# A change to a kernel

A Trainium2 kernel in raw Bass for eight cores. Each change is traced through the code before it is run; then its result is given, and at the end why.

## The inputs

From the reference program:

~~~python
kernel_name = 'mk_conv_preact_d2_conv_nchw128_67c502'
_drawn_inputs = setup_inputs
def setup_inputs(seed: int = 0):
    np.random.seed(seed)
    _w = jnp.asarray
    def _rec_inputs():
        import jax
        import jax.numpy as jnp
        _gk = jax.random.key(seed)
        x = -0.000125 + 0.9999 * jax.random.normal(jax.random.fold_in(_gk, 1), (16, 128, 128, 128), jnp.float32)
        return x
    x = _rec_inputs()
    def _L0_conv_setup():
        import jax, jax.numpy as jnp
        import numpy as np
        key = jax.random.key(seed)
        k1, k2 = jax.random.split(key)
        x = jax.random.normal(k1, (16, 128, 128, 128), dtype=jnp.float32)
        weight = jax.random.normal(k2, (128, 128, 3, 3), dtype=jnp.float32)
        return {'x': x, 'weight': weight}
    _L0_conv_all = _L0_conv_setup()
    _L0_conv_in = {k: v for k, v in _L0_conv_all.items() if k in ('weight', )}
    del _L0_conv_all
    def _L1_conv_setup():
        import jax, jax.numpy as jnp
        import numpy as np
        key = jax.random.key(seed)
        k1, k2 = jax.random.split(key)
        z_e = jax.random.normal(k1, (32, 128, 64, 64), dtype=jnp.float32)
        embedding = jax.random.normal(k2, (512, 128), dtype=jnp.float32)
        return {'z_e': z_e, 'embedding': embedding}
    _L1_conv_all = _L1_conv_setup()
    _L1_conv_in = {k: v for k, v in _L1_conv_all.items() if k in ('embedding', )}
    del _L1_conv_all
    return {
        "x": x,
        "L0_conv_weight": _L0_conv_in["weight"],
        "L1_conv_embedding": _L1_conv_in["embedding"],
    }
def setup_inputs(seed=0):
    import zlib
    import numpy as np
    out = dict(_drawn_inputs(seed))
    spreads = {}
    factors = {}
    for name, (base, spread) in spreads.items():
        noise = np.random.default_rng([zlib.crc32(name.encode()), seed]).standard_normal(out[name].shape)
        drawn = base * np.exp(spread * noise) if base else spread * noise
        out[name] = jnp.asarray(drawn.astype(out[name].dtype))
    for name, factor in factors.items():
        out[name] = (out[name] * factor).astype(out[name].dtype)
    return out
~~~

## The kernel

This version passes the check below. Parts that the changes do not touch are left out, as marked.

~~~python
from contextlib import ExitStack
import numpy as np
import concourse.bass as bass
from concourse import mybir
F32 = mybir.dt.float32
F16 = mybir.dt.float16
I32 = mybir.dt.int32
U32 = mybir.dt.uint32
ALU = mybir.AluOpType
ACT = mybir.ActivationFunctionType
AX = mybir.AxisListType
P = 128
CORES = 8
IMGS, H, W = 16 // CORES, 128, 128
CODES = 512
BLOCKS = CODES // P
TAPS = 9
SEGS = 4
KW = 3
# ... lines 20 to 22 left out
CH = ROWS * W
TILES = CH // P
CPI = H // ROWS
PPI = CPI // 2
PAIRS = IMGS * PPI
HALO = 2
GROUP = 4
EPS = 1e-5
SLOTS = 2 * TILES
ADDS = (6, 4)
L_VQ = PPI + 2
L_OUT = L_VQ + 1
L_BN = PPI + 1
RING = PAIRS
EARLY = PPI + 2
LOADS = 4
ACT_PAIRS = tuple(range(0, PPI - 2, 2))
BN_PAIRS = [tuple(p for p in range(PPI) if m > 0 or p not in ACT_PAIRS) for m in range(IMGS)]
ACT_SHARE = len(ACT_PAIRS) / PPI
CODE_BUFFERS = 4
PLACES = 4
SCORE_BANKS = 3
SUM_BANKS = 3
FIRST_SUM = 2 * (PAIRS + 1 - L_OUT)
ALL_TILES = PAIRS * SLOTS
ZS = 64.0
WS = 256.0
C_ID, C_GRP = 0, P
C_ALL = 2 * P
SU_EMAX = 3
# ... lines 53 to 72 stand in the diff
    return ADDS[0] * min(p, PPI) + ADDS[1] * max(p - PPI, 0) + n
def constants():
    c = np.zeros((P, C_ALL), np.float32)
    c[:, C_ID:C_ID + P] = np.eye(P)
    c[:, C_GRP:C_GRP + P] = np.kron(np.eye(P // GROUP), np.full((GROUP, GROUP), 1.0 / GROUP))
    return c
def walk(step):
    stages = (("build", -1, PAIRS - 1), ("conv", 0, PAIRS), ("end", 1, PAIRS + 1), ("zb", -1, PAIRS - 2),
              ("vq", L_VQ, PAIRS + L_VQ), ("vq_next", L_VQ - 1, PAIRS + L_VQ - 1),
              ("out", L_OUT, PAIRS + L_OUT), ("out_late", L_OUT + 1, PAIRS + L_OUT + 1))
    for t in range(-1, PAIRS + L_OUT + 1):
        step(t, {stage for stage, lo, hi in stages if lo <= t < hi})
def tile_of(t, j):
    return SLOTS * (t - L_VQ) + j
def program(nc, x, weight, embedding, const, out):
    ctx = ExitStack()
    with ctx:
        def sb(name, shape, dt=F32):
            return ctx.enter_context(nc.sbuf_tensor(name, shape, dt))
        def pb(name, shape, dt=F32):
            return ctx.enter_context(nc.psum_tensor(name, shape, dt))
        def sem(name):
            return ctx.enter_context(nc.semaphore(name))
# ... lines 96 to 101 stand in the diff
        eR = sb("eR", [P, 2, BLOCKS, P], F16)
        code_bias = sb("code_bias", [P, CODES])
        zb = [sb(f"zb{k}", [P, 2 * COUPLES + HALO, W + HALO]) for k in range(2)]
        t32 = [sb(f"t32{k}", [P, COUPLES, W + HALO]) for k in range(2)]
        th = sb("th", [P, 2, SEGS, COUPLES, W + HALO], F16)
        junk = sb("junk", [P, 2 * CH], mybir.dt.bfloat16)
        z32v = sb("z32v", [P, CH])
        zv = [sb(f"zv{h}", [P, 2, CH], F16) for h in range(2)]
        scores = [sb(f"scores{q}", [P, CODES]) for q in range(TILES)]
        best = [sb(f"best{q}", [P, 8]) for q in range(TILES)]
        place = [sb(f"place{n}", [P, TILES, 8], U32) for n in range(PLACES)]
        codes = [sb(f"codes{n}", [P, TILES, P]) for n in range(CODE_BUFFERS)]
# ... lines 114 to 120 stand in the diff
        small = sb("small", [P, 16])
        conv_scale = small[:, 0:1]
        code_scale = small[:, 1:2]
        neg_conv_scale = small[:, 3:4]
        conv_unscale = sb("conv_unscale", [P, 1])[:, :]
        def scratch(slot, shape):
            n = int(np.prod(shape))
            names = "abc"[:len(shape)]
            flat = ring[:, slot:slot + 2].rearrange("p s c e w -> p (s c e w)")[:, 0:n]
            return flat.rearrange(f"p ({' '.join(names)}) -> p {' '.join(names)}",
                                  **{k: v for k, v in zip(names[1:], shape[1:])})
# ... lines 132 to 136 left out
        e_nat = sb("e_nat", [P, BLOCKS, P])[:, :, :]
        e_sc = sb("e_sc", [P, BLOCKS, P])[:, :, :]
        diag = sb("diag", [P, BLOCKS, P])[:, :, :]
        ones = sb("ones", [P, P])[:, :]
        ps_m = [pb(f"ps_m{s}", [P, CH]) for s in range(SEGS)]
        ps_score = [pb(f"ps_score{k}", [P, CODES]) for k in range(SCORE_BANKS)]
        ps_code = pb("ps_code", [P, CH])
        ps_t16 = [ps[:, 0:P // 2].bitcast(F16) for ps in ps_score[1:3]]
        loaded = [sem(f"loaded{n}") for n in range(LOADS)]
        bn_done = sem("bn_done")
        mix_done = sem("mix_done")
        gathered = [sem(f"gathered{n}") for n in range(CODE_BUFFERS)]
        stored = [sem(f"stored{h}") for h in range(2)]
        stat_done = [None, sem("stat1_done"), sem("stat2_done")]
        zb_done = sem("zb_done")
        t32_done = sem("t32_done")
        thi_done = sem("thi_done")
        th_done = [sem(f"th_done{s}") for s in range(SEGS)]
        seg_done = sem("seg_done")
        x1_done = sem("x1_done")
        x_kept = sem("x_kept")
        m1_done = sem("m1_done")
# ... lines 159 to 164 stand in the diff
        score_done = sem("score_done")
        best_done = sem("best_done")
        place_done = sem("place_done")
        code_done = sem("code_done")
        out_done = sem("out_done")
# ... lines 170 to 175 stand in the diff
        su_pe = sem("su_pe")
        su_pool = sem("su_pool")
        codes_dve = sem("codes_dve")
        codes_pe = sem("codes_pe")
        xp = x.rearrange("b c (k r) w -> c b k (r w)", r=2 * ROWS)
        ov = out.rearrange("b c (k r) w -> c b k (r w)", r=2 * ROWS)
        def pixels(pair):
            return ring[:, pair % RING, :, :, :].rearrange("p c e w -> p (c e w)")
        def slot(pair, h):
            return pixels(pair)[:, h * CH:(h + 1) * CH]
        def rows(pair, e):
            return ring[:, pair % RING, :, e, :]
        def seg_input(p, s):
            i, j, op = ((1, 2, ALU.add), (2, 1, ALU.subtract), (0, 2, ALU.subtract), (3, 1, ALU.subtract))[s]
# ... lines 190 to 192 left out
        def kept_scaled(p):
            return p >= PPI
        def begun_by_pe(y):
            return y == 0
        def couples(ps):
            return ps[:, :].rearrange("p (k w) -> p k w", w=W)
        def sum_bank(y):
            return ps_m[1 + y % SUM_BANKS][:, :] if y >= FIRST_SUM else ps_code[:, :]
        def gn_bank(gn):
            return ps_m[0] if gn == (2, IMGS - 1) else ps_code
        def wait_loaded(eng, p):
            eng.wait_ge(loaded[p % LOADS], 16 * (p // LOADS + 1))
        def wait_gathered(eng, c):
            eng.wait_ge(gathered[c % CODE_BUFFERS], 16 * TILES * (c // CODE_BUFFERS + 1))
        def transform(eng, p, s):
# ... lines 208 to 211 left out
            elif p >= 1:
# ... lines 213 to 215 left out
        def lo(eng, p, s):
            eng.wait_ge(thi_done, SEGS * p + s + 1)
            eng.tensor_tensor(th[:, 1, s, :, :], t32[s % 2][:, :, :], th[:, 0, s, :, :],
                              ALU.subtract).then_inc(th_done[s], 1)
        def lo_vq(eng, p, h):
            eng.wait_ge(zhv_done, 2 * p + h + 1)
            eng.tensor_tensor(zv[h][:, 1, :], z32v[:, :], zv[h][:, 0, :], ALU.subtract).then_inc(zv_done, 1)
# ... lines 223 to 226 left out
        def _(sp):
            sp.dma_start(cst[:, :], const).then_inc(in_const, 16)
# ... lines 229 to 231 left out
            def load(p):
                if p >= LOADS:
                    sp.wait_ge(loaded[p % LOADS], 16 * (p // LOADS))
                sp.dma_start(pixels(p), xp[:, p // PPI, p % PPI, :]).then_inc(loaded[p % LOADS], 16)
            def store(p):
                sp.wait_ge(out_done, 2 * (p + 1))
                if p >= 2:
                    sp.wait_ge(stored[p % 2], 16 * (p // 2))
                sp.dma_start(ov[:, p // PPI, p % PPI, :], pixels(p)).then_inc(stored[p % 2], 16)
            for p in range(EARLY):
                load(p)
            sp.wait_ge(su_dve, SU_DONE)
            for p in range(EARLY, PAIRS):
                load(p)
            for p in range(PAIRS):
                store(p)
            for n in range(2):
                sp.wait_ge(stored[n], 16 * (PAIRS // 2))
# ... lines 250 to 264 stand in the diff
                if n == 0 and p % PPI == 0:
                    act.wait_ge(shift2_done, p // PPI + 1)
                if p > 0 or n == 1:
                    act.wait_ge(stat_done[2], 2 * p + n)
                else:
                    act.wait_ge(stat_done[1], 2 * len(ACT_PAIRS))
                nc.scalar.activation(junk[:, :], pixels(p), (ACT.Identity, ACT.Square)[n],
                                     bias=neg_shift2[p // PPI][:, :], accum_out=stat[2][:, n, p, :],
                                     scale=conv_scale if kept_scaled(p) else 1.0
                                     ).then_inc(stat_done[2], 1)
            def scalars(k, m):
                return dict(bias=gn_ab[k][m][:, 1:2], scale=gn_ab[k][m][:, 0:1])
            def z_conv(p):
                m, first = p // PPI, p % PPI == 0
                if first:
                    act.wait_ge(gn_ready[1], m + 1)
# ... lines 281 to 284 left out
                if first:
                    last = ring[:, (p + PPI - 1) % RING, COUPLES - 1, :, :]
# ... lines 287 to 290 left out
                if p > 0:
                    act.wait_ge(zb_done, 3 * p + 1)
                    nc.scalar.activation(zb[p % 2][:, HALO:, HALO:],
                                         pixels(p).rearrange("p (r w) -> p r w", w=W), ACT.Identity,
                                         **scalars(1, m)).then_inc(zb_done, 1)
                act.wait_ge(zb_done, 3 * p + 2)
                r0 = 0 if first else HALO
                nc.scalar.copy(zb[p % 2][:, r0:, 0:HALO], zb[p % 2][:, r0:, W:]).then_inc(zb_done, 1)
            def hi(p, s):
                n = SEGS * p + s
                act.wait_ge(t32_done, n + 1)
                if p >= 1:
                    act.wait_ge(seg_done, n - SEGS + 1)
                nc.scalar.copy(th[:, 0, s, :, :], t32[s % 2][:, :, :]).then_inc(thi_done, 1)
# ... lines 305 to 310 stand in the diff
                nc.scalar.activation(z32v[:, :], slot(p, h), ACT.Identity, bias=gn_ab[2][m][:, 1:2],
                                     scale=gn_ab[2][m][:, unit:unit + 1]).then_inc(z32v_done, 1)
            def hi_vq(p, h):
                c = 2 * p + h
                if c >= 2:
                    act.wait_ge(score_done, TILES * (c - 1))
                act.wait_ge(z32v_done, c + 1)
                nc.scalar.copy(zv[h][:, 0, :], z32v[:, :]).then_inc(zhv_done, 1)
            def keep_x(p, e):
                act.wait_ge(x1_done, adds(p - 1, 3 + e if kept_scaled(p - 1) else 5 + e))
                nc.scalar.mul(couples(ps_m[2 + e]), rows(p, e), conv_unscale).then_inc(x_kept, 1)
            def keep_m1(p):
# ... lines 323 to 325 left out
                nc.scalar.copy(m1[:, :, :], couples(ps_m[0])).then_inc(m1_done, 1)
            def begin_sum(y):
                if y < FIRST_SUM:
                    act.wait_ge(out_done, y)
                elif y < FIRST_SUM + SUM_BANKS:
                    act.wait_ge(x1_done, adds(PAIRS))
                else:
                    act.wait_ge(out_done, y - SUM_BANKS + 1)
                nc.scalar.mul(sum_bank(y), slot(y // 2, y % 2),
                              conv_scale if kept_scaled(y // 2) else 1.0).then_inc(sum_begun, 1)
            def keep_sum(y):
# ... lines 337 to 343 stand in the diff
                    if j == 1 and "out_late" in on:
                        keep_sum(2 * (t - 1 - L_OUT) + 1)
                    if j == 1 and "conv" in on and kept_scaled(t):
                        keep_x(t, 1)
                    if j == 2 and "conv" in on and kept_scaled(t):
                        keep_m1(t)
                    if j == 7 and "build" in on and kept_scaled(t + 1):
                        keep_x(t + 1, 0)
                    if j in (1, 3) and "end" in on:
                        stats2(t - 1, j // 2)
                    if j in (3, 7) and "out" in on and not begun_by_pe(2 * (t - L_OUT) + j // 4):
                        begin_sum(2 * (t - L_OUT) + j // 4)
                    if j in (2, 3, 5, 7) and "build" in on:
                        hi(t + 1, {2: 0, 3: 1, 5: 2, 7: 3}[j])
                    if j == (7 if t == -1 else 4) and "zb" in on:
                        z_conv(t + 2)
                    if gn_now("root", t, j) is not None:
# ... lines 361 to 374 stand in the diff
                stats1(p)
            gn_root((1, 0))
            walk(step)
        @block.gpsimd
        def _(pool):
            pool.wait_ge(su_dve, SU_EMAX)
            nc.gpsimd.partition_all_reduce(small[:, 9:10], small[:, 8:9], P,
                                           bass.bass_isa.ReduceOp.max).then_inc(su_pool, 1)
            def gather(i):
                c, q = i // TILES, i % TILES
                pool.wait_ge(place_done, i + 1)
                if c >= CODE_BUFFERS and q == 0:
                    pool.wait_ge(code_done, c - CODE_BUFFERS + 1)
                nc.gpsimd.indirect_dma_start(
                    codes[c % CODE_BUFFERS][:, q, :], None, embedding,
# ... lines 390 to 396 stand in the diff
                    if j == 0 and "conv" in on and t < L_VQ:
                        lo(pool, t, 3)
                    if j == 1 and t == -1:
                        pool.wait_ge(t32_done, 1)
# ... lines 401 to 414 stand in the diff
                    mm = nc.tensor.transpose(ps_m[n][:, s * P:(s + 1) * P], w_seg[:, SEGS * n + s, :],
                                             cst[:, C_ID:C_ID + P])
                mm.then_inc(su_pe, 1)
            pe.wait_ge(su_dve, SU_DONE)
            def turn_codes(b):
                pe.wait_ge(codes_dve, CODES_SPLIT + 2 * b)
                if b == BLOCKS:
                    for n in range(BLOCKS):
                        mm = nc.tensor.matmul(ps_score[0][:, n * P:(n + 1) * P], ones, diag[:, n, :],
                                              start=True, stop=True)
                    mm.then_inc(codes_pe, 1)
# ... lines 426 to 444 stand in the diff
                    pe.wait_ge(th_done[s], p + 1)
                else:
                    pe.wait_ge(thi_done, SEGS * p + s + 1)
                    if s >= 2 and kept_scaled(p):
                        pe.wait_ge(x_kept, 2 * (p - PPI) + s - 1)
                    elif s == 0 and p >= 1 and kept_scaled(p - 1):
                        pe.wait_ge(m1_done, p - PPI)
                    elif p >= 1:
                        pe.wait_ge(x1_done, adds(p - 1, ((2, 4, 5, 6), (0, 2))[kept_scaled(p - 1)][s]))
                for n in (range(2 * KW), range(2 * KW, len(products)))[part]:
                    j, wp, zp = products[n]
                    mm = nc.tensor.matmul(couples(ps_m[s]), wT[:, wp, KW * s + j, :],
                                          th[:, zp, s, :, HALO - j:HALO - j + W],
# ... lines 458 to 460 left out
                if part:
                    mm.then_inc(seg_done, 1)
            def score(i):
                c, q = i // TILES, i % TILES
                if i == 0:
                    pe.wait_ge(codes_dve, CODES_DONE)
# ... lines 467 to 477 left out
            def begin_sum(y):
                nc.tensor.matmul(sum_bank(y), cst[:, C_ID:C_ID + P],
                                 slot(y // 2, y % 2), start=True, stop=False)
            def add_codes(y):
# ... lines 482 to 484 left out
                for n in range(TILES):
                    mm = nc.tensor.matmul(sum_bank(y)[:, n * P:(n + 1) * P], codes[y % CODE_BUFFERS][:, n, :],
                                          cst[:, C_ID:C_ID + P], start=False, stop=(n == TILES - 1),
                                          skip_group_check=not begun_by_pe(y))
                mm.then_inc(code_done, 1)
            def step(t, on):
                for j in range(SLOTS):
                    if "conv" in on and t == L_VQ:
                        segment(t, j // 2, j % 2)
                    if "vq" in on:
                        score(tile_of(t, j))
                    if "out_late" in on and j == 1:
                        add_codes(2 * (t - 1 - L_OUT) + 1)
                    if "out" in on and j in (3, 7) and begun_by_pe(2 * (t - L_OUT) + j // 4):
                        begin_sum(2 * (t - L_OUT) + j // 4)
                    if "out" in on and j == 5:
# ... lines 501 to 513 stand in the diff
            v = nc.vector
            links = [0]
            def bn_stats(p, h):
                m = p // PPI
                wait_loaded(dve, p)
                v.bn_stats(bn[m][:, 2 * BN_PAIRS[m].index(p % PPI) + h, :], slot(p, h)
                           ).then_inc(bn_done, 1)
            def bn_pair(p):
                for h in range(2):
                    bn_stats(p, h)
# ... lines 524 to 539 stand in the diff
                dve.wait_ge(su_dve, links[0])
            def scale_embedding():
                dve.wait_ge(in_const, 16)
                v.tensor_scalar(e_sc, e_nat, small[:, 7:8], None, ALU.mult).then_inc(codes_dve, 1)
                dve.wait_ge(codes_dve, 1)
                v.tensor_copy(eR[:, 0], e_sc).then_inc(codes_dve, 1)
                v.tensor_tensor(e_nat, e_sc, e_sc, ALU.mult).then_inc(codes_dve, 1)
                dve.wait_ge(codes_dve, 3)
                v.tensor_tensor(eR[:, 1], e_sc, eR[:, 0], ALU.subtract).then_inc(codes_dve, 1)
                v.tensor_reduce(small[:, 12:16], e_nat, AX.X, ALU.add).then_inc(codes_dve, 1)
                dve.wait_ge(codes_dve, 5)
                for b in range(BLOCKS):
                    v.tensor_scalar(diag[:, b, :], cst[:, C_ID:C_ID + P], small[:, 12 + b:13 + b],
# ... lines 553 to 558 stand in the diff
            dve.wait_ge(in_w, 16)
            link(v.tensor_reduce(small[:, 4:5], w_nat.rearrange("p a b -> p (a b)"), AX.X, ALU.max,
                                 apply_absolute_value=True))
            dve.wait_ge(in_e, 16)
            link(v.tensor_reduce(small[:, 5:6], e_nat.rearrange("p a b -> p (a b)"), AX.X, ALU.max,
                                 apply_absolute_value=True))
            link(v.tensor_copy(small[:, 8:9], small[:, 5:6]))
            assert links[0] == SU_EMAX
            dve.wait_ge(su_pool, 1)
            link(v.tensor_copy(small[:, 5:6], small[:, 9:10]))
            link(v.tensor_scalar(small[:, 4:6], small[:, 4:6], 2.0 ** -80, 2.0 ** 80, ALU.max, ALU.min))
            link(v.tensor_scalar(small[:, 10:12].bitcast(I32), small[:, 4:6].bitcast(I32), 0x7F800000,
                                 None, ALU.bitwise_and))
            link(v.reciprocal(small[:, 6:8], small[:, 10:12]))
            link(v.tensor_scalar(small[:, 6:8], small[:, 6:8], WS, None, ALU.mult))
            link(v.tensor_scalar(conv_scale, small[:, 10:11], 1.0 / (WS * ZS), None, ALU.mult))
            link(v.tensor_scalar(neg_conv_scale, conv_scale, -1.0, None, ALU.mult))
            link(v.reciprocal(conv_unscale, conv_scale))
            link(v.tensor_scalar(code_scale, small[:, 11:12], 1.0 / WS, None, ALU.mult))
            link(v.tensor_scalar(small[:, 2:3], small[:, 11:12], -0.5 * ZS / WS, None, ALU.mult))
# ... lines 579 to 581 left out
            v.tensor_scalar(seg[2], f0, small[:, 6:7], None, ALU.mult).then_inc(su_dve, 1)
            v.tensor_scalar(seg[3], f2, small[:, 6:7], None, ALU.mult).then_inc(su_dve, 1)
            v.tensor_scalar(w_mid, f1, small[:, 6:7], 0.5, ALU.mult, ALU.mult).then_inc(su_dve, 1)
            dve.wait_ge(su_dve, SU_SCALED)
            v.tensor_tensor(w_sum, seg[2], seg[3], ALU.add).then_inc(su_dve, 1)
            dve.wait_ge(su_dve, SU_SCALED + 1)
            v.scalar_tensor_tensor(seg[0], w_sum, 0.5, w_mid, ALU.mult, ALU.add).then_inc(su_dve, 1)
            v.scalar_tensor_tensor(seg[1], w_sum, 0.5, w_mid, ALU.mult, ALU.subtract).then_inc(su_dve, 1)
            for p in BN_PAIRS[0][:2]:
                for h in range(2):
                    bn_stats(p, h)
            for part in range(2):
                for n in range(KW):
                    turned = ps_m[n][:, :].rearrange("p (s o) -> p s o", o=P)
                    w_hi, w_lo = (wT[:, k, SEGS * n:SEGS * (n + 1), :] for k in range(2))
                    if part == 0:
                        dve.wait_ge(su_pe, n + 1)
                        v.tensor_copy(w_hi, turned).then_inc(su_dve, 1)
                    else:
                        dve.wait_ge(su_dve, SU_SEGS + n + 1)
                        v.tensor_tensor(w_lo, turned, w_hi, ALU.subtract).then_inc(su_dve, 1)
            for p in BN_PAIRS[0][2:5]:
# ... lines 604 to 606 left out
            for p in BN_PAIRS[0][5:-1]:
                for h in range(2):
                    bn_stats(p, h)
            mix_sums()
            for h in range(2):
                bn_stats(BN_PAIRS[0][-1], h)
            def keep_codes(b):
                for part in range(2 if b < BLOCKS else 1):
                    dve.wait_ge(codes_pe, 2 * b + part + 1)
                    if b < BLOCKS:
                        v.tensor_copy(eT[:, part, b * P:(b + 1) * P], ps_t16[part]).then_inc(codes_dve, 1)
                    else:
                        v.tensor_scalar(code_bias[:, :], ps_score[0][:, :], small[:, 2:3], None,
# ... lines 620 to 693 stand in the diff
                                gn_ab[1][0][:, 0:1], gn_ab[1][0][:, 1:2], ALU.mult, ALU.add).then_inc(zb_done, 1)
            def top(i):
                c, q = i // TILES, i % TILES
                dve.wait_ge(score_done, i + 1)
                if c >= 1:
                    dve.wait_ge(place_done, i - TILES + 1)
                if i == 0:
                    dve.wait_ge(codes_dve, CODES_DONE)
                v.tensor_tensor_reduce(scores[q][:, :], ps_score[i % SCORE_BANKS][:, :],
                                       code_bias[:, :], 1.0, -3.0e38, ALU.add, ALU.max,
                                       best[q][:, 0:1]).then_inc(best_done, 1)
            def find(i):
                c, q = i // TILES, i % TILES
# ... lines 707 to 711 left out
            def add(p, s, e, turn):
                dve.wait_ge(seg_done, SEGS * p + s + 1)
                if turn > 2:
                    dve.wait_ge(x1_done, adds(p, turn - 2))
                v.scalar_tensor_tensor(rows(p, e), couples(ps_m[s]),
                                       neg_conv_scale if e == 1 and s == 1 else conv_scale, rows(p, e),
                                       ALU.mult, ALU.add).then_inc(x1_done, 1)
            def add_middle(p, e):
                dve.wait_ge(seg_done, SEGS * p + 2)
                dve.wait_ge(m1_done, p - PPI + 1)
                dve.wait_ge(x_kept, 2 * (p - PPI) + 1 + e)
                v.tensor_tensor(rows(p, e), m1[:, :, :], couples(ps_m[1]), (ALU.add, ALU.subtract)[e]
                                ).then_inc(x1_done, 1)
            def add_edge(p, e):
                dve.wait_ge(seg_done, SEGS * p + 3 + e)
                dve.wait_ge(x1_done, adds(p, 1 + e))
                v.tensor_tensor(rows(p, e), rows(p, e), couples(ps_m[2 + e]), ALU.add).then_inc(x1_done, 1)
            def step(t, on):
                for j in range(SLOTS):
                    i = tile_of(t, j)
                    if "vq" in on:
# ... lines 733 to 735 left out
                    if j == 0 and "end" in on:
                        add_edge(t - 1, 1) if kept_scaled(t - 1) else add(t - 1, 3, 1, 6)
                    if j == 2 and "conv" in on and not kept_scaled(t):
                        add(t, 0, 0, 1)
                        add(t, 0, 1, 2)
                    if j == 4 and "conv" in on and kept_scaled(t):
                        add_middle(t, 0)
                        add_middle(t, 1)
                    if j == 4 and "conv" in on and not kept_scaled(t):
                        add(t, 1, 0, 3)
                        add(t, 1, 1, 4)
                    if j == 6 and "conv" in on:
                        add_edge(t, 0) if kept_scaled(t) else add(t, 2, 0, 5)
                    if j in (3, 5, 7) and "build" in on:
                        lo(dve, t + 1, (j - 3) // 2)
                    if j == 1 and "conv" in on and t >= L_VQ:
                        lo(dve, t, 3)
                    if j == 1 and t >= 0 and t + L_BN + 2 < PAIRS:
# ... lines 754 to 760 stand in the diff
                        z_rows_0()
# ... lines 762 to 770 stand in the diff
    import concourse.bacc as bacc
    from concourse.bass_utils import run_bass_kernel_spmd
    nc = bacc.Bacc("TRN2", target_bir_lowering=False, num_devices=1)
    args = [nc.dram_tensor(f"in_{name}", shape, F32, kind="ExternalInput").ap()
            for name, shape in (("x", (IMGS,) + tuple(x.shape[1:])), ("weight", L0_conv_weight.shape),
                                ("embedding", L1_conv_embedding.shape), ("const", (P, C_ALL)))]
    args.append(nc.dram_tensor("out_0", (IMGS,) + tuple(x.shape[1:]), F32, kind="ExternalOutput").ap())
    program(nc, *args)
    x = np.asarray(x)
    shared = {"in_weight": np.ascontiguousarray(L0_conv_weight),
              "in_embedding": np.ascontiguousarray(L1_conv_embedding), "in_const": constants()}
    in_maps = [dict(shared, in_x=np.ascontiguousarray(x[IMGS * c:IMGS * (c + 1)]))
# ... lines 783 to 785 left out
~~~

## The check

Each version is built for the chip and then run in the instruction-level simulator with its race detector on. The run must end, and the outputs must be finite and agree with the reference within bounds. A version can fail by a data race, a semaphore race, a deadlock, NaN or inf, wrong values, a read of memory that it has not written, or a refusal by the build. The simulator fills memory that was never written with NaN and refuses most reads of bytes that still belong to an earlier tile.

## Change 1, to the kernel above

~~~diff
--- before.py
+++ after.py
@@ -53,20 +53,19 @@
 SU_SCALED = 16
 SU_SEGS = SU_SCALED + 3
 SU_DONE = SU_SEGS + 2 * KW
-CODES_SPLIT = 7 + BLOCKS + TILES
+CODES_SPLIT = 8 + BLOCKS + TILES
 CODES_DONE = CODES_SPLIT + 2 * BLOCKS + 1
-GN_DVE = 13
-GN_MEANS, GN_DIST, GN_VAR = 4, 7, 8
+GN_DVE = 8
 GN_TURN = {(1, 0): 0, (1, 1): 1, (2, 0): 2, (2, 1): 3}
-def gn_slots(t):
-    return {"means": (t, 0), "sums0": (t, 2), "distance": (t, 3), "sums1": (t, 4),
-            "variance": (t, 5), "root": (t, 5), "scalars": (t, 6)}
-GN_SLOT = {(1, 1): gn_slots(PPI - 3), (2, 0): gn_slots(L_VQ - 1),
-           (2, 1): {"means": (PAIRS, 4), "sums0": (PAIRS, 5), "distance": (PAIRS, 6), "sums1": (PAIRS, 7),
-                    "variance": (PAIRS + 1, 0), "root": (PAIRS + 1, 0), "scalars": (PAIRS + 1, 1)}}
+GN_SLOT = {(1, 1): {"means": (PPI - 3, 0), "sums": (PPI - 3, 4), "variance": (PPI - 3, 5), "root": (PPI - 3, 6),
+                    "scalars": (PPI - 3, 7)},
+           (2, 0): {"sums": (L_VQ - 2, 7), "variance": (L_VQ - 1, 0), "root": (L_VQ - 1, 1),
+                    "scalars": (L_VQ - 1, 2)},
+           (2, 1): {"sums": (PAIRS, 5), "variance": (PAIRS, 6), "root": (PAIRS, 7), "scalars": (PAIRS + 1, 0)}}
+Z_LATE = (L_VQ - 1, 3)
 def gn_now(part, t, j):
     for gn, slots in GN_SLOT.items():
-        if slots[part] == (t, j):
+        if slots.get(part) == (t, j):
             return gn
     return None
 def adds(p, n=0):
@@ -96,6 +95,7 @@
         ring = sb("ring", [P, RING, COUPLES, 2, W])
         cst = sb("cst", [P, C_ALL])
         id16 = sb("id16", [P, P], F16)
+        grp_px = sb("grp_px", [P, P])
         m1 = sb("m1", [P, COUPLES, W])
         wT = sb("wT", [P, 2, SEGS * KW, P], F16)
         eT = sb("eT", [P, 2, CODES], F16)
@@ -114,7 +114,7 @@
         bn = [sb(f"bn{m}", [P, 2 * len(BN_PAIRS[m]), 6]) for m in range(IMGS)]
         mix = sb("mix", [P, 8])
         stat = [None, sb("stat1", [P, 2, PPI, 1]), sb("stat2", [P, 2, PAIRS, 1])]
-        neg_shift1 = sb("neg_shift1", [P, 1])
+        neg_shift1 = [sb(f"neg_shift1{m}", [P, 1]) for m in range(IMGS)]
         neg_shift2 = [sb(f"neg_shift2{m}", [P, 1]) for m in range(IMGS)]
         gn_ab = [None] + [[sb(f"gn_ab{k}{m}", [P, 3]) for m in range(IMGS)] for k in (1, 2)]
         gt = sb("gt", [P, 16])
@@ -159,6 +159,8 @@
         sum_begun = sem("sum_begun")
         shift_done = sem("shift_done")
         shift2_done = sem("shift2_done")
+        shift_pe = sem("shift_pe")
+        gn_means = sem("gn_means")
         z32v_done = sem("z32v_done")
         zhv_done = sem("zhv_done")
         zv_done = sem("zv_done")
@@ -170,6 +172,7 @@
         gn_dve = sem("gn_dve")
         gn_pe = sem("gn_pe")
         gn_act = sem("gn_act")
+        gn_scaled = sem("gn_scaled")
         gn_ready = [None, sem("gn_ready1"), sem("gn_ready2")]
         in_const, in_w, in_e = sem("in_const"), sem("in_w"), sem("in_e")
         su_dve = sem("su_dve")
@@ -250,15 +253,15 @@
         @block.scalar
         def _(act):
             def gn_root(gn):
-                act.wait_ge(gn_dve, GN_DVE * GN_TURN[gn] + GN_VAR)
-                nc.scalar.activation(gt[:, 11:12], gt[:, 10:11], ACT.Sqrt).then_inc(gn_act, 1)
+                act.wait_ge(gn_dve, GN_DVE * GN_TURN[gn] + 3)
+                nc.scalar.activation(gt[:, 6:7], gt[:, 5:6], ACT.Sqrt, scale=-1.0).then_inc(gn_act, 1)
             def stats1(p):
                 i = ACT_PAIRS.index(p)
                 for n in range(2):
                     if i > 0 or n == 1:
                         act.wait_ge(stat_done[1], 2 * i + n)
                     nc.scalar.activation(junk[:, :], pixels(p), (ACT.Identity, ACT.Square)[n],
-                                         bias=neg_shift1[:, :], accum_out=stat[1][:, n, i, :]
+                                         bias=neg_shift1[0][:, :], accum_out=stat[1][:, n, i, :]
                                          ).then_inc(stat_done[1], 1)
             def stats2(p, n):
                 act.wait_ge(x1_done, adds(p + 1))
@@ -305,6 +308,7 @@
             def z_vq(p, h):
                 c, m = 2 * p + h, p // PPI
                 act.wait_ge(gn_ready[2], m + 1)
+                act.wait_ge(gn_scaled, m + 1)
                 if c >= 1:
                     act.wait_ge(zv_done, c)
                 unit = 2 if kept_scaled(p) else 0
@@ -337,7 +341,7 @@
                 act.wait_ge(code_done, y + 1)
                 nc.scalar.copy(slot(y // 2, y % 2), sum_bank(y)).then_inc(out_done, 1)
             def step(t, on):
-                z_late = gn_now("scalars", t, 6) == (2, 0)
+                z_late = t == Z_LATE[0]
                 if t == -1:
                     z_conv(0)
                 for j in range(SLOTS):
@@ -361,14 +365,14 @@
                         gn_root(gn_now("root", t, j))
                     if "vq_next" in on:
                         for h in range(2):
-                            if j == (7 if z_late else 2 + 4 * h):
+                            if j == (Z_LATE[1] if z_late else 2 + 4 * h):
                                 z_vq(t + 1 - L_VQ, h)
                                 hi_vq(t + 1 - L_VQ, h)
                     if j == 5 and "out" in on:
                         keep_sum(2 * (t - L_OUT))
             act.wait_ge(in_const, 16)
-            wait_loaded(act, 0)
-            nc.scalar.mul(neg_shift1[:, :], pixels(0)[:, 0:1], -1.0).then_inc(shift_done, 1)
+            act.wait_ge(shift_pe, 1)
+            nc.scalar.mul(neg_shift1[0][:, :], ps_code[:, 0:1], -1.0).then_inc(shift_done, 1)
             act.wait_ge(shift_done, 1)
             for p in ACT_PAIRS:
                 wait_loaded(act, p)
@@ -390,7 +394,7 @@
                     bass.IndirectOffsetOnAxis(ap=place[c % PLACES][:, q, 0:1], axis=0)
                     ).then_inc(gathered[c % CODE_BUFFERS], 16)
             def step(t, on):
-                z_late = gn_now("scalars", t, 6) == (2, 0)
+                z_late = t == Z_LATE[0]
                 for j in range(SLOTS):
                     if 0 <= tile_of(t, j) - 2 < ALL_TILES:
                         gather(tile_of(t, j) - 2)
@@ -401,14 +405,19 @@
                     turns = (0, 2, 4, 6) if "vq" in on else (1, 2, 4, 6)
                     if j in turns and "build" in on and (t, j) != (-1, 1):
                         transform(pool, t + 1, turns.index(j))
-                    if j == (7 if z_late else 4 if "build" in on else 3) and "vq_next" in on:
+                    if j == (Z_LATE[1] if z_late else 4 if "build" in on else 3) and "vq_next" in on:
                         lo_vq(pool, t + 1 - L_VQ, 0)
-                    if z_late and j == 7:
+                    if (t, j) == Z_LATE:
                         lo_vq(pool, t + 1 - L_VQ, 1)
             walk(step)
         @block.tensor
         def _(pe):
+            def group_shift(m):
+                wait_loaded(pe, m * PPI)
+                nc.tensor.matmul(ps_code[:, 4 * m:4 * m + 1], cst[:, C_GRP:C_GRP + P], pixels(m * PPI)[:, 0:1],
+                                 start=True, stop=True).then_inc(shift_pe, 1)
             pe.wait_ge(in_const, 16)
+            group_shift(0)
             pe.wait_ge(su_dve, SU_SEGS)
             for n in range(KW):
                 for s in range(SEGS):
@@ -426,19 +435,19 @@
                     return
                 for part in range(2):
                     nc.tensor.transpose(ps_t16[part], eR[:, part, b, :], id16[:, :]).then_inc(codes_pe, 1)
-            def gn_sums(gn, part):
-                turn, sums = GN_TURN[gn], gn_bank(gn)
-                grp = cst[:, C_GRP:C_GRP + P]
-                if part == 0:
-                    pe.wait_ge(gn_dve, GN_DVE * turn + GN_MEANS)
-                    if sums is ps_m[0]:
+            def gn_sums(gn):
+                n, m = gn
+                if n == 1:
+                    pe.wait_ge(gn_means, GN_TURN[gn] + 1)
+                    mm = nc.tensor.matmul(gn_bank(gn)[:, 0:2], cst[:, C_GRP:C_GRP + P], gt[:, 2:4],
+                                          start=True, stop=True)
+                else:
+                    pe.wait_ge(stat_done[2], 2 * PPI * (m + 1))
+                    if gn_bank(gn) is ps_m[0]:
                         pe.wait_ge(m1_done, PPI)
-                    nc.tensor.matmul(sums[:, 0:2], grp, gt[:, 2:4],
-                                     start=True, stop=True).then_inc(gn_pe, 1)
-                else:
-                    pe.wait_ge(gn_dve, GN_DVE * turn + GN_DIST)
-                    nc.tensor.matmul(sums[:, 2:3], grp, gt[:, 7:8],
-                                     start=True, stop=True).then_inc(gn_pe, 1)
+                    mm = nc.tensor.matmul(gn_bank(gn)[:, 0:2 * PPI].rearrange("p (n k) -> p n k", k=PPI), grp_px[:, :],
+                                          stat[2][:, :, m * PPI:(m + 1) * PPI, 0], start=True, stop=True)
+                mm.then_inc(gn_pe, 1)
             products = [(j, wp, 0) for j in range(KW) for wp in range(2)] + [(j, 0, 1) for j in range(KW)]
             def segment(p, s, part):
                 if part == 1:
@@ -501,13 +510,12 @@
                         add_codes(2 * (t - L_OUT))
                     if "conv" in on and t != L_VQ:
                         segment(t, j // 2, j % 2)
-                    for part in range(2):
-                        if gn_now(f"sums{part}", t, j) is not None:
-                            gn_sums(gn_now(f"sums{part}", t, j), part)
+                    if gn_now("sums", t, j) is not None:
+                        gn_sums(gn_now("sums", t, j))
                 if 1 <= t <= BLOCKS + 1:
                     turn_codes(t - 1)
-            for part in range(2):
-                gn_sums((1, 0), part)
+            gn_sums((1, 0))
+            group_shift(1)
             walk(step)
         @block.vector
         def _(dve):
@@ -524,16 +532,9 @@
             def mix_sums():
                 n = len(ACT_PAIRS)
                 dve.wait_ge(stat_done[1], 2 * n)
-                v.tensor_reduce(gt[:, 0:2], stat[1][:, :, 0:n, 0], AX.X, ALU.add).then_inc(gn_dve, 1)
-                dve.wait_ge(gn_dve, 1)
-                v.tensor_scalar(gt[:, 4:6], gt[:, 0:2], 1.0 / (ACT_SHARE * H * W), None,
-                                ALU.mult).then_inc(gn_dve, 1)
-                dve.wait_ge(gn_dve, 2)
-                v.tensor_tensor(mix[:, 2:3], gt[:, 4:5], neg_shift1[:, :], ALU.subtract).then_inc(mix_done, 1)
-                v.scalar_tensor_tensor(mix[:, 3:4], gt[:, 4:5], gt[:, 4:5], gt[:, 5:6], ALU.mult,
-                                       ALU.subtract).then_inc(mix_done, 1)
-                dve.wait_ge(mix_done, 2)
-                v.tensor_scalar(mix[:, 5:6], mix[:, 3:4], ACT_SHARE, None, ALU.mult).then_inc(mix_done, 1)
+                v.tensor_reduce(mix[:, 0:2], stat[1][:, :, 0:n, 0], AX.X, ALU.add).then_inc(mix_done, 1)
+                dve.wait_ge(mix_done, 1)
+                v.tensor_scalar(mix[:, 2:4], mix[:, 0:2], 1.0 / (H * W), None, ALU.mult).then_inc(mix_done, 1)
             def link(ins):
                 links[0] += 1
                 ins.then_inc(su_dve, 1)
@@ -553,6 +554,8 @@
                                     None, ALU.mult).then_inc(codes_dve, 1)
                 v.memset(ones, 1.0).then_inc(codes_dve, 1)
                 v.tensor_copy(id16[:, :], cst[:, C_ID:C_ID + P]).then_inc(codes_dve, 1)
+                v.tensor_scalar(grp_px[:, :], cst[:, C_GRP:C_GRP + P], 1.0 / (H * W), None,
+                                ALU.mult).then_inc(codes_dve, 1)
                 for k in range(TILES):
                     v.memset(best[k][:, :], 3.0e38).then_inc(codes_dve, 1)
                 dve.wait_ge(codes_dve, CODES_SPLIT)
@@ -620,74 +623,63 @@
                                         ALU.mult).then_inc(codes_dve, 1)
             def gn_part(gn, part):
                 k, m = gn
-                turn = GN_TURN[gn]
-                sums = gn_bank(gn)
+                base = GN_DVE * GN_TURN[gn]
                 def col(n):
                     return gt[:, n:n + 1]
-                def after(step):
-                    dve.wait_ge(gn_dve, GN_DVE * turn + step)
-                if part == "means" and (k, m) == (1, 0):
-                    dve.wait_ge(bn_done, 2 * len(BN_PAIRS[0]))
-                    v.bn_aggr(mix[:, 0:2], bn[0][:, :, :]).then_inc(mix_done, 1)
-                    dve.wait_ge(mix_done, 4)
-                    v.tensor_tensor(mix[:, 4:5], mix[:, 2:3], mix[:, 0:1], ALU.subtract).then_inc(mix_done, 1)
-                    dve.wait_ge(mix_done, 5)
-                    v.scalar_tensor_tensor(mix[:, 6:7], mix[:, 1:2], ACT_SHARE - 1, mix[:, 5:6],
-                                           ALU.mult, ALU.add).then_inc(mix_done, 1)
-                    v.tensor_scalar(mix[:, 7:8], mix[:, 4:5], ACT_SHARE * (ACT_SHARE - 1), None,
-                                    ALU.mult).then_inc(mix_done, 1)
-                    dve.wait_ge(mix_done, 7)
-                    v.scalar_tensor_tensor(col(2), mix[:, 4:5], ACT_SHARE, mix[:, 0:1], ALU.mult,
+                def after(n):
+                    dve.wait_ge(gn_dve, base + n)
+                if part == "means":
+                    dve.wait_ge(bn_done, 2 * sum(len(BN_PAIRS[n]) for n in range(m + 1)))
+                    dve.wait_ge(shift_done, m + 1)
+                    v.bn_aggr(mix[:, 4:6], bn[m][:, :, :]).then_inc(mix_done, 1)
+                    dve.wait_ge(mix_done, 3 + 3 * m)
+                    first = gt[:, 2:4] if m > 0 else mix[:, 6:8]
+                    v.tensor_tensor(first[:, 0:1], mix[:, 4:5], neg_shift1[m][:, :], ALU.add).then_inc(mix_done, 1)
+                    dve.wait_ge(mix_done, 4 + 3 * m)
+                    square = v.scalar_tensor_tensor(first[:, 1:2], first[:, 0:1], first[:, 0:1], mix[:, 5:6],
+                                                    ALU.mult, ALU.add)
+                    if m > 0:
+                        square.then_inc(gn_means, 1)
+                    else:
+                        square.then_inc(mix_done, 1)
+                        dve.wait_ge(mix_done, 5)
+                        v.scalar_tensor_tensor(gt[:, 2:4], mix[:, 6:8], 1.0 - ACT_SHARE, mix[:, 2:4],
+                                               ALU.mult, ALU.add).then_inc(gn_means, 1)
+                elif part == "variance":
+                    sums = gn_bank(gn)
+                    dve.wait_ge(gn_pe, GN_TURN[gn] + 1)
+                    if k == 1:
+                        v.tensor_copy(gt[:, 0:2], sums[:, 0:2]).then_inc(gn_dve, 1)
+                    else:
+                        v.tensor_reduce(gt[:, 0:2], sums[:, 0:2 * PPI].rearrange("p (n k) -> p n k", k=PPI),
+                                        AX.X, ALU.add).then_inc(gn_dve, 1)
+                    after(1)
+                    v.scalar_tensor_tensor(col(4), col(0), col(0), col(1), ALU.mult,
+                                           ALU.subtract).then_inc(gn_dve, 1)
+                    after(2)
+                    v.tensor_scalar(col(5), col(4), 0.0, EPS, ALU.min, ALU.subtract).then_inc(gn_dve, 1)
+                    shift = neg_shift1[m] if k == 1 else neg_shift2[m]
+                    v.scalar_tensor_tensor(col(10), col(0), -1.0, shift[:, :], ALU.mult,
                                            ALU.add).then_inc(gn_dve, 1)
-                    v.scalar_tensor_tensor(col(3), mix[:, 7:8], mix[:, 4:5], mix[:, 6:7], ALU.mult,
-                                           ALU.add).then_inc(gn_dve, 1)
-                elif part == "means" and k == 1:
-                    dve.wait_ge(bn_done, 2 * (len(BN_PAIRS[0]) + len(BN_PAIRS[1])))
-                    v.bn_aggr(gt[:, 4:6], bn[1][:, :, :]).then_inc(gn_dve, 2)
-                    after(2)
-                    v.tensor_copy(col(2), col(4)).then_inc(gn_dve, 1)
-                    v.tensor_scalar(col(3), col(5), -1.0, None, ALU.mult).then_inc(gn_dve, 1)
-                elif part == "means":
-                    dve.wait_ge(stat_done[k], 2 * PPI * (m + 1))
-                    v.tensor_reduce(gt[:, 0:2], stat[k][:, :, m * PPI:(m + 1) * PPI, 0], AX.X, ALU.add).then_inc(gn_dve, 1)
-                    after(1)
-                    v.tensor_scalar(gt[:, 4:6], gt[:, 0:2], 1.0 / (H * W), None,
-                                    ALU.mult).then_inc(gn_dve, 1)
-                    after(2)
-                    v.tensor_tensor(col(2), col(4), neg_shift2[m][:, :], ALU.subtract).then_inc(gn_dve, 1)
-                    v.scalar_tensor_tensor(col(3), col(4), col(4), col(5), ALU.mult,
-                                           ALU.subtract).then_inc(gn_dve, 1)
-                elif part == "distance":
-                    dve.wait_ge(gn_pe, 2 * turn + 1)
-                    v.tensor_copy(gt[:, 8:10], sums[:, 0:2]).then_inc(gn_dve, 1)
-                    v.tensor_tensor(col(6), col(2), sums[:, 0:1], ALU.subtract).then_inc(gn_dve, 1)
+                else:
+                    if k == 1:
+                        after(4)
+                        v.tensor_copy(neg_shift2[m][:, :], col(10)).then_inc(shift2_done, 1)
+                    dve.wait_ge(gn_act, GN_TURN[gn] + 1)
+                    v.reciprocal(col(7), col(6)).then_inc(gn_dve, 1)
+                    after(5)
+                    v.scalar_tensor_tensor(col(8), col(7), col(5), col(7), ALU.mult, ALU.mult).then_inc(gn_dve, 1)
                     after(6)
-                    v.tensor_tensor(col(7), col(6), col(6), ALU.mult).then_inc(gn_dve, 1)
-                elif part == "variance":
-                    dve.wait_ge(gn_pe, 2 * turn + 2)
+                    v.tensor_scalar(col(9), col(8), 0.5, 1.5, ALU.mult, ALU.add).then_inc(gn_dve, 1)
                     after(7)
-                    v.scalar_tensor_tensor(col(10), sums[:, 2:3], EPS, col(9),
-                                           ALU.add, ALU.subtract).then_inc(gn_dve, 1)
-                else:
-                    dve.wait_ge(gn_act, turn + 1)
-                    v.reciprocal(col(12), col(11)).then_inc(gn_dve, 1)
-                    after(9)
-                    v.scalar_tensor_tensor(col(13), col(12), col(10), col(12), ALU.mult,
+                    v.scalar_tensor_tensor(gn_ab[k][m][:, 0:1], col(9), ZS, col(7), ALU.mult,
                                            ALU.mult).then_inc(gn_dve, 1)
-                    after(10)
-                    v.tensor_scalar(col(14), col(13), -0.5, 1.5, ALU.mult, ALU.add).then_inc(gn_dve, 1)
-                    after(11)
-                    v.scalar_tensor_tensor(gn_ab[k][m][:, 0:1], col(14), ZS, col(12), ALU.mult,
-                                           ALU.mult).then_inc(gn_dve, 1)
-                    after(12)
-                    v.tensor_scalar(gn_ab[k][m][:, 2:3], gn_ab[k][m][:, 0:1], conv_scale, None,
-                                    ALU.mult).then_inc(gn_dve, 1)
-                    after(GN_DVE)
-                    v.scalar_tensor_tensor(gn_ab[k][m][:, 1:2], col(8), -1.0, gn_ab[k][m][:, 0:1],
-                                           ALU.mult, ALU.mult).then_inc(gn_ready[k], 1)
-                    if k == 1:
-                        v.tensor_scalar(neg_shift2[m][:, :], col(2), -1.0, None, ALU.mult
-                                        ).then_inc(shift2_done, 1)
+                    after(8)
+                    v.tensor_tensor(gn_ab[k][m][:, 1:2], col(10), gn_ab[k][m][:, 0:1], ALU.mult
+                                    ).then_inc(gn_ready[k], 1)
+                    if k == 2:
+                        v.tensor_scalar(gn_ab[k][m][:, 2:3], gn_ab[k][m][:, 0:1], conv_scale, None,
+                                        ALU.mult).then_inc(gn_scaled, 1)
             def z_rows_0():
                 dve.wait_ge(gn_ready[1], 1)
                 v.tensor_scalar(zb[0][:, HALO:, HALO:], pixels(0).rearrange("p (r w) -> p r w", w=W),
@@ -754,7 +746,7 @@
                         bn_pair(t + L_BN + 2)
                     if j == 7 and "vq_next" in on and lo_vq_on_dve(t + 1 - L_VQ, 1):
                         lo_vq(dve, t + 1 - L_VQ, 1)
-                    for part in ("means", "distance", "variance", "scalars"):
+                    for part in ("means", "variance", "scalars"):
                         if gn_now(part, t, j) is not None:
                             gn_part(gn_now(part, t, j), part)
                     if t == -1 and j == 0:
@@ -762,9 +754,12 @@
                         transform(dve, 0, 0)
                     if t == -1 and j in (3, 5, 7):
                         bn_pair(PPI + (j - 3) // 2)
+                if t == 0:
+                    dve.wait_ge(shift_pe, IMGS)
+                    v.tensor_scalar(neg_shift1[1][:, :], ps_code[:, 4:5], -1.0, None, ALU.mult).then_inc(shift_done, 1)
                 if 1 <= t <= BLOCKS + 1:
                     keep_codes(t - 1)
-            for part in ("means", "distance", "variance", "scalars"):
+            for part in ("means", "variance", "scalars"):
                 gn_part((1, 0), part)
             walk(step)
 def kernel(x, L0_conv_weight, L1_conv_embedding):
~~~

### Trace

1. The hunks in order.
- Constants: CODES_SPLIT gains 1, GN_DVE goes 13 to 8, GN_SLOT is rewritten, and Z_LATE=(L_VQ-1,3) is new.
- Buffers: `grp_px` [P,128] is new and `neg_shift1` becomes a list per image.
- Semaphores: `shift_pe`, `gn_means` and `gn_scaled` are new.
- ACT: the root reads gt 5 and writes gt 6 with scale -1. The shift comes from `ps_code[:,0:1]`. `z_vq` also waits on `gn_scaled`.
- ACT and Pool: the late VQ work moves to slot 3.
- PE: `group_shift(0)` and `group_shift(1)` write ps_code columns 0 and 4. `gn_sums` becomes one matmul.
- DVE: `mix_sums`, `gn_part` and the `grp_px` fill are rewritten, and a shift for image 1 is computed after t=0.

2. Sizes. ps_m holds CH fp32 values within one bank, which fits ROWS=4, CH=512, PPI=16, PAIRS=32, L_VQ=18, L_OUT=19, TILES=4, BLOCKS=4. `grp_px` adds 512 bytes per partition. The large printed buffers come to about 199 KiB with a 128 KiB ring, against roughly 208 usable, so space is not close.

3. Does CODES_SPLIT still count right? `scale_embedding` makes 5 increments, then 4 for diag, then ones, id16 and grp_px, then 4 for best. That is 16, and 8+4+4=16. PE reads `grp_px` first at t=16, after `turn_codes` waited for `CODES_SPLIT`. Both counts agree.

4. mix_done. `mix_sums` gives 1 and 2. For m=0, bn_aggr gives 3 (wait 3), the shift add gives 4 (wait 4), and the square gives 5 (wait 5). For m=1, bn_aggr gives 6 (wait 3+3), and the add gives 7 (wait 4+3). The square increments `gn_means` to 2, and PE waits GN_TURN+1, which is 1 then 2. Nothing is short.

5. gn_dve per turn. Variance makes 1 (copy or reduce), 2 (col 4), 3 (col 5) and 4 (col 10). Scalars make 5 (reciprocal), 6, 7 and 8. The waits are 1, 2, 4 for the copy to neg_shift2, then 5, 6, 7, 8. ACT waits for base+3, at which col 5 is complete. The last tensor_tensor increments only gn_ready, and the next base is 8*turn. The counts match GN_DVE.

6. Values. `ps_code` column 0 is the group mean of the first pixel, so `neg_shift1` is constant over a group. ACT sums divided by H*W equal ACT_SHARE times the shifted moments. The BN moments are mean+neg_shift and its square plus the variance, weighted by 1-ACT_SHARE. Column 4 is mean²-E², which is minus the variance. Column 5 is min(·,0)-EPS, and Sqrt with scale -1 gives sqrt(var+eps). Column 8 is -v·r² and column 9 is 1.5-0.5·v·r², a Newton step. Column 10 is -mean+neg_shift, minus the true mean. The offset is column 10 times the scale. For k=2, 16 sums of 1024 pixels divided by 16384 give the mean, with neg_shift2 also group-constant. The algebra holds.

7. Operands. The k=2 matmul reads [P,2,16] fp32 from SBUF and writes 32 columns of one bank, then DVE reduces [P,2,16]. Each DVE instruction has one PSUM tensor. These are legal.

8. Can the new schedule block?
- Image 1: `bn_pair(t+19)` ends with pair 31 at t=12, and means are at (13,0), sums (13,4), variance (13,5), root (13,6), scalars (13,7). `z_conv(16)` is at t=14.
- (2,0): stats2(15) is at t=16, j=1 and 3, giving stat_done 32. PE sums are at (16,7), variance (17,0), root (17,1), scalars (17,2), and ACT `z_vq` at (17,3).
- Pool at (17,3) does lo_vq(0,0), which lets `z_vq(0,1)` pass its zv_done wait, then lo_vq(0,1). ACT's hi(18,1) stands before it and needs Pool's transform from j=2.
- (2,1): stats2(31) at t=32, j=1 and 3, precedes sums at (32,5), in ps_m[0]. Its m1_done wait covers the last read, and the sum banks are ps_code and, from `FIRST_SUM` on, ps_m[1..3].
No cycle appears. The body of `lo_vq_on_dve` is left out.

9. The early shift. PE `group_shift(0)` waits loaded[0]. ACT waits shift_pe 1, reads ps_code and increments shift_done. PE next writes ps_code in `gn_sums((1,0))`, after gn_means 1, which DVE gives only after shift_done 1. That write is ordered after ACT's read. shift_done goes from 1 (ACT) to 2 (DVE, after t=0), and the DVE increment follows its own wait for 1, so the wait for 1 cannot be met wrongly.

10. The second shift. Does anything hold `group_shift(1)` back? PE issues
`gn_sums((1, 0))`
`group_shift(1)`
with `wait_loaded(pe, m * PPI)` between. Load 16 is in the EARLY=18 loads, and it is ordered only against SP, not DVE. Meanwhile DVE in variance waits `gn_pe, GN_TURN[gn] + 1`, which is 1, and runs `v.tensor_copy(gt[:, 0:2], sums[:, 0:2])` with sums = ps_code. The gn_pe increment sits on the first matmul. The second matmul writes `ps_code[:, 4:5]`, the same 2 KiB bank on all four quadrants. No wait puts it after the copy, and DVE's `dve.wait_ge(shift_pe, IMGS)` comes only after t=0, much later than the copy.

11. Do disjoint columns excuse that? The Trainium skill's PSUM page says a TensorE write and a VectorE read in one bank and quadrant collide even at different addresses, and asks for semaphores by bank. The replaced sequence had kept this rule: the second sums matmul waited for GN_DIST, after both DVE reads of the bank. The new pair has no such edge. Clearing the written bits by start=True leaves the data of columns 0 and 1, so values alone would survive in a model without collisions.

12. The later ps_code users: DVE reads column 4 after shift_pe 2, then increments shift_done to 2. Means for (1,1) wait for that, and `gn_sums((1,1))` waits gn_means 2. This one is ordered.

13. Weighing. Counts, values and schedule hold. The one fault is the unordered pair in ps_code: PE's `group_shift(1)` write against DVE's first variance copy, issued right behind one another before the walk. The forecast is a data race reported as a PSUM bank conflict. The remaining doubt is whether the check sees accesses to disjoint columns, or only actual overlap in time. If it does not see them, the version should pass.

Verdict before the run: it fails with a data race (chance of passing: 40 in 100).

### Result

The version failed with a data race.

~~~text
PsumBankConflict: PSUM bank conflict (core 0): DVE READ(ps_code) and the earlier PE WRITE(ps_code) both use PSUM bank 7, partitions 0-31, and nothing orders them: the earlier instruction is PE instruction #15 and engine DVE is only synchronized with PE instructions through #14.
Prior Instruction I-3362 :  PE Matmult wait:S[loaded0]>=80 out=[dt.float32@ps_code_set+4:[[512, 128], [1, 1]]] in=[dt.float32@ring_set+16384:[[32768, 128], [1, 1]], dt.float32@cst_set+128:[[256, 128], [1, 128]]] start_tensor_calc=True stop_tensor_calc=True tile_size=(128, 128) tile_position=(0, 0)  update:S[shift_pe]++1
Current Instruction I-6511 : DVE TensorCopy wait:S[gn_pe]>=1 out=[dt.float32@gt_set:[[16, 128], [1, 2]]] in=[dt.float32@ps_code_set:[[512, 128], [1, 2]]]  update:S[gn_dve]++1
~~~

## Trying a fix

Step 10 already found this. The Matmult that updates `shift_pe` and writes `ps_code_set+4` is `group_shift(1)`, PE #15; its wait of 80 on `loaded0` is pair 16's load. The TensorCopy waiting for `gn_pe` 1 orders DVE only through #14, the sums. PE has to wait for that copy, which is `gn_dve` count 1.

~~~diff
--- before.py
+++ after.py
@@ -516,4 +516,5 @@
                     turn_codes(t - 1)
             gn_sums((1, 0))
+            pe.wait_ge(gn_dve, 1)
             group_shift(1)
             walk(step)
~~~

The first `gn_dve` increment sits on the only DVE read of `ps_code` in turn 0, so the wait puts PE's write after it. No cycle arises: that copy needs only `gn_pe` 1, given before. Later `gn_dve` increments follow the counted one on DVE. Column 4's read is ordered before the next sums by `shift_done` and `gn_means`. No count or space total changes. What remains is a second fault that this early stop hid, perhaps in the late schedule. Chance of passing: 86 in 100.

The patched version passed the check.

The pass confirms that the pair in `ps_code` is now ordered and that this early stop hid no further fault the check sees; the patched version was not run on a chip. The wait on `gn_dve` cures the fault with no more order than the pair needs. It gives up only the overlap of `group_shift(1)` with the first variance copy. Putting the second shift in a bank that nothing uses then would be another mend.

## Why change 1 failed

The rule that decides the case goes by bank and quadrant, so columns 0-1 against column 4 do not help. It comes from the Trainium skill's PSUM page. Before the change image 1 had no shift matmul, and nothing wrote this bank unguarded after the sums.

On hardware the values read could be wrong. The page measures a TensorE write against a VectorE read in one bank and quadrant, when they overlap, as `PSUM_COLLISION` with wrong read data. Whether these two overlap in time was not measured.

The trace in hindsight. The forecast before the run was right. Step 10 decided it, and step 11 added the bank rule. The recounts of mix_done (5, then 6 and 7), gn_dve (8 a turn) and CODES_SPLIT (16) agree with the code. Step 2 took its shapes partly from left-out lines; the message's row of 512 for `ps_code` and ring offset 16384 = 16·1024 agree with CH=512. Step 8's "No cycle appears" left `lo_vq_on_dve` unseen. The result settles the doubt in step 13: the checker does report disjoint columns of one bank. The pass of the patched version bears out the reading that the rest is sound in the simulator.

To carry over. When a change adds a matmul into a PSUM bank that another engine reads or writes, look for waits that order it before or after each of those accesses, by bank and quadrant and not by column; here the wait on its own input load did not do that.
